# A change to a kernel

A Trainium2 kernel in raw Bass. Each change is traced through the code before it is run; then its result is given, and at the end why.

## The inputs

From the reference program:

~~~python
kernel_name = 'mk_decoder_postln_d2_seqx_r8_8a3c34'
~~~

The reference program's inputs, by name, type and shape:

~~~text
x: float32 [16, 128, 128]
ctx_2048: float32 [16, 128, 256]
mask_BxS2_fk1: float32 [16, 128]
L0_attn_norm_w: float32 [4, 128]
L0_attn_norm_b: float32 [4, 128]
L0_attn_in_proj_w: float32 [4, 512, 128]
L0_attn_conv_w: float32 [4, 256, 4]
L0_attn_conv_b: float32 [4, 256]
L0_attn_x_proj_w: float32 [4, 40, 256]
L0_attn_dt_proj_w: float32 [4, 256, 8]
L0_attn_dt_proj_b: float32 [4, 256]
L0_attn_A_log: float32 [4, 256, 16]
L0_attn_D: float32 [4, 256]
L0_attn_out_proj_w: float32 [4, 128, 256]
L0_attn_normf_w: float32 [128]
L0_attn_normf_b: float32 [128]
L0_xattn_W_src: float32 [256, 256]
L0_xattn_b_src: float32 [256]
L0_xattn_W_tgt: float32 [128, 128]
L0_xattn_b_tgt: float32 [128]
L0_xattn_W_out: float32 [128, 256]
L0_xattn_b_out: float32 [128]
L0_ffn_wqkv: float32 [2, 128, 1536]
L0_ffn_q_scale: float32 [2, 64]
L0_ffn_k_scale: float32 [2, 64]
L0_ffn_wo: float32 [2, 512, 128]
L0_ffn_ln_g: float32 [2, 128]
L0_ffn_ln_b: float32 [2, 128]
L0_ffn_w1: float32 [2, 128, 682]
L0_ffn_b1: float32 [2, 682]
L0_ffn_w2: float32 [2, 341, 128]
L0_ffn_b2: float32 [2, 128]
L1_attn_w_attn: float32 [384, 128]
L1_attn_b_attn: float32 [384]
L1_attn_w_proj: float32 [128, 128]
L1_attn_b_proj: float32 [128]
L1_xattn_Wq: float32 [128, 1024]
L1_xattn_Wkv: float32 [256, 2048]
L1_xattn_null_kv: float32 [2, 64]
L1_xattn_Wout: float32 [1024, 128]
L1_xattn_ln_scale: float32 [128]
L1_xattn_ln_bias: float32 [128]
L1_ffn_ln_g: float32 [128]
L1_ffn_ln_b: float32 [128]
L1_ffn_w1: float32 [512, 128]
L1_ffn_w2: float32 [128, 512]
~~~

## The kernel

This version passes the check below. Parts that the changes do not touch are left out, as marked.

~~~python
from contextlib import ExitStack
import numpy as np
import concourse.bass as bass
from concourse import mybir
ALU = mybir.AluOpType
ACT = mybir.ActivationFunctionType
F32 = mybir.dt.float32
BF16 = mybir.dt.bfloat16
U16 = mybir.dt.uint16
U32 = mybir.dt.uint32
AX = mybir.AxisListType
P = 128
NB = 16
T = 128
C = 128
BANK = 512
QB = 4
QT = QB * T
SEM_BASE = 140
NEG = -1e30
ML = 4
MD = 256
MC = MD // P
DS = 16
# ... lines 25 to 38 left out
TINY = 2.0 ** -6
def quadratic():
    quad = 1.0 / 3 - 3.0 / 8 * TINY
# ... lines 42 to 44 left out
class Scope:
    def __init__(self, nc, ctx, tag):
        self.nc, self.ctx, self.tag = nc, ctx, tag
        self.nums = []
    def sb(self, name, shape, dt=F32):
        return self.ctx.enter_context(self.nc.sbuf_tensor(f"{self.tag}_{name}", shape, dt))
    def banks(self, name="ps"):
        return self.ctx.enter_context(self.nc.psum_tensor(f"{self.tag}_{name}", [P, 8, BANK], F32))
    def sem(self, name):
        num = SEM_BASE + len(self.nums)
        self.nums.append(num)
        return self.ctx.enter_context(self.nc.semaphore(f"{self.tag}_{name}", num=num))
    def barrier(self):
        self.nc.all_engine_barrier(sems_to_clear=range(self.nums[0], self.nums[-1] + 1))
class Chain:
    def __init__(self, eng, sem):
        self.eng, self.sem, self.n = eng, sem, 0
    def link(self, ins):
        self.n += 1
        ins.then_inc(self.sem, 1)
        self.eng.wait_ge(self.sem, self.n)
# ... lines 66 to 83 left out
class Weights:
    def __init__(self, nc, ctx, tag, w_dram, rows_dram=None):
        self.tag, self.w_dram, self.rows_dram = tag, w_dram, rows_dram
        self.W = ctx.enter_context(nc.sbuf_tensor(tag + "_W", [P, w_dram.shape[1]], F32))
        if rows_dram is not None:
            self.rows = ctx.enter_context(nc.sbuf_tensor(tag + "_rows", [P, rows_dram.shape[0], C], F32))
        self.loaded = ctx.enter_context(nc.semaphore(tag + "_weights_loaded"))
    def start(self, sp):
        sp.dma_start(self.W[:, :], self.w_dram).then_inc(self.loaded, 16)
        if self.rows_dram is not None:
            sp.dma_start(self.rows[:, :, :], self.rows_dram.partition_broadcast(P)).then_inc(self.loaded, 16)
    def wait(self, eng):
        eng.wait_ge(self.loaded, 16 if self.rows_dram is None else 32)
class Resident:
    def __init__(self, nc, ctx, tag, src, view=None):
        self.src = src
        self.tile = ctx.enter_context(nc.sbuf_tensor(tag, [P] + list(src.shape[1:]), F32))
        self.loaded = ctx.enter_context(nc.semaphore(tag + "_in"))
    def start(self, sp):
        sp.dma_start(self.tile[tuple(slice(None) for _ in self.src.shape)], self.src).then_inc(self.loaded, 16)
    def wait(self, eng):
        eng.wait_ge(self.loaded, 16)
class Masks:
    def __init__(self, nc, ctx, mask_t, mask_r):
        self.mask_t, self.mask_r = mask_t, mask_r
        self.col = ctx.enter_context(nc.sbuf_tensor("mask_col", [P, NB], F32))
        self.row = ctx.enter_context(nc.sbuf_tensor("mask_row", [P, NB * T], F32))
        self.loaded = ctx.enter_context(nc.semaphore("mask_in"))
    def start(self, sp):
        sp.dma_start(self.col[:, :], self.mask_t).then_inc(self.loaded, 16)
        sp.dma_start(self.row[:, :], self.mask_r.partition_broadcast(P)).then_inc(self.loaded, 16)
    def wait(self, eng):
        eng.wait_ge(self.loaded, 32)
class Keys:
    NQ, NC = NB // QB, 8
    def __init__(self, nc, ctx, weights, context, stage):
        self.weights, self.context = weights, context
        self.dram = nc.dram_tensor("keys_dram", [self.NQ, self.NC, P, QT], F32)
        self.stage = stage[:, :, :].rearrange("p b c -> p (b c)").rearrange("p (s t) -> p s t", t=QT)
        self.SLOTS = NB * C // QT
        self.stored = ctx.enter_context(nc.semaphore("keys_stored"))
        self.items = [(n, c) for n in range(self.NQ) for c in range(self.NC)]
    def product(self, pe, bank, i, kc):
        n, c = self.items[i]
        wk = self.weights.tile[:, :].rearrange("p (k n) -> p k n", k=2)
        return pe.matmul(bank, wk[:, kc, c * P:(c + 1) * P], self.context.tile[:, kc, n * QT:(n + 1) * QT], start=(kc == 0), stop=(kc == 1))
    def keep(self, act, bank, i):
        if i >= self.SLOTS:
            act.wait_ge(self.stored, 16 * (i - self.SLOTS + 1))
        return act.copy(self.stage[:, i % self.SLOTS, :], bank)
    def store(self, sp, i):
        n, c = self.items[i]
# ... lines 136 to 147 stand in the diff
        tok = (n * QB + b) * T
        for kc in range(2):
            ins = pe.matmul(bank, self.context.tile[:, kc, tok:tok + T], wv[:, kc, half * BANK:(half + 1) * BANK], start=(kc == 0), stop=(kc == 1))
        return ins
# ... lines 152 to 157 stand in the diff
        sb = lambda n, shape: ctx.enter_context(nc.sbuf_tensor("null_" + n, shape, F32))
        self.nk, self.nv, self.wqn, self.qn = sb("k", [P, dh]), sb("v", [P, dh + 1]), sb("wqn", [P, H]), sb("qn", [P, H * dh])
        self.loaded = ctx.enter_context(nc.semaphore("null_in"))
    def start(self, sp):
        sp.dma_start(self.nk[:, :], self.nk_dram.partition_broadcast(P)).then_inc(self.loaded, 16)
        sp.dma_start(self.nv[:, 0:self.dh], self.nv_dram.partition_broadcast(P)).then_inc(self.loaded, 16)
    def wait(self, eng):
        eng.wait_ge(self.loaded, 32)
    def project(self, dve, chain):
        by_head = lambda t: t.rearrange("p (h d) -> p h d", h=self.H)
        chain.link(dve.memset(self.nv[:, self.dh:self.dh + 1], 1.0))
        chain.link(dve.tensor_tensor(by_head(self.qn[:, :]), by_head(self.weights.W[:, 0:self.H * self.dh]),
                                     bc(self.nk[:, :].unsqueeze(1), [P, self.H, self.dh]), ALU.mult))
        chain.link(dve.tensor_reduce(self.wqn[:, :], by_head(self.qn[:, :]), AX.X, ALU.add))
class KeyHalves:
    def __init__(self, nc, ctx, keys):
        self.keys = keys
        self.tile = ctx.enter_context(nc.sbuf_tensor("key_halves", [P, 16, QT], F32))
        self.loaded = [ctx.enter_context(nc.semaphore(f"key_halves_in{n}")) for n in range(Keys.NQ)]
        self.halves = self.tile[:, :, :].rearrange("p (c e) t -> p c e t", e=2)
    def load(self, sp, n, c):
        for e in range(2):
            rows = slice(64 * e, 64 * e + 64)
            sp.dma_start(self.tile[rows, 2 * c + e, :], self.keys.dram[n, c, rows, :]).then_inc(self.loaded[n], 16)
    def start(self, sp):
        for c in range(Keys.NC):
            self.load(sp, 0, c)
    def wait(self, eng, n=0):
        eng.wait_ge(self.loaded[n], 32 * Keys.NC)
# ... lines 187 to 189 left out
def load_constants(nc, k, x, cst):
    with ExitStack() as ctx:
        s = Scope(nc, ctx, "c")
        loaded, cast = s.sem("loaded"), s.sem("cast")
        stage = s.sb("stage", [P, 3 * P])
        with nc.Block() as block:
            @block.sync
            def _(sp):
                sp.dma_start(k["X"][:, :, :], x).then_inc(loaded, 16)
                sp.dma_start(k["ident"][:, :], cst["mats"][:, 0:P]).then_inc(loaded, 16)
                sp.dma_start(k["shift"][:, :], cst["mats"][:, P:2 * P]).then_inc(loaded, 16)
                sp.dma_start(stage[:, :], cst["mats"][:, 2 * P:5 * P]).then_inc(loaded, 16)
            @block.vector
            def _(dve):
# ... lines 204 to 206 left out
                dve.wait_ge(loaded, 64)
                dve.tensor_copy(k["identb"][:, :], k["ident"][:, :]).then_inc(cast, 1)
                dve.tensor_copy(k["masks"][:, :], stage[:, :]).then_inc(cast, 1)
                dve.tensor_copy(k["R"][:, :, :], k["X"][:, :, :]).then_inc(cast, 1)
        s.barrier()
def mamba_phase(nc, k, w_dram, taps_dram, first_weights, next_weights, side, x):
    R, ident, neghalf = k["R"], k["ident"], k["neghalf"]
    NQ = NB // QB
# ... lines 215 to 218 left out
    SLOTS = 4
    STEPS = 2 * MC
    NC = DS // 2
    H_SLOTS = 6
    rows_dram = nc.dram_tensor("m_rows_dram", [2, 2 * DS, QT], F32)
    with ExitStack() as ctx:
# ... lines 225 to 271 left out
        row_of = lambda g, which: rows[:, g // STEPS % SLOTS, which, (g // MC % 2) * QT:(g // MC % 2 + 1) * QT]
        rows_in = [q[f"rows_in{slot}"] for slot in range(SLOTS)]
# ... lines 274 to 286 left out
                 24: [("series", 1), ("pick", 0)], 25: [("add", 0), ("pick", 1)], 26: [("add", 1)], 27: [("dtu", 1)], 28: [("dtt", 0)], 29: [("dttc", 0)], 30: [("dtu", 0)]}
        GATE = 8
        BACK = {3: 3, 6: 5, 8: 12, 11: 14, 14: 25}
        back_of = lambda g: g % MC == 1 and g % NK // MC in BACK
        backs = lambda g: sum(1 for e in range(g + 1) if back_of(e))
        order = {}
        def numbered(items):
# ... lines 294 to 300 stand in the diff
            return ps[:, RING_BANKS[(n - 1) % 2], :]
        def given(eng, n):
            eng.wait_ge(q["a_done"], n)
            return ring_bank(n)
        held = [None]
        layer_slot = lambda j: (j + 1) // NQ % 2
        def ahead_tensor(pe, ar, w, i, j, to, three):
# ... lines 308 to 313 left out
            elif w == "in":
                pe.wait_ge(q["a_used"], taken("turn", 0, j))
                pe.matmul(ar.fill(pe), inw[layer_slot(j)][:, MD + i * P:MD + (i + 1) * P], hT[:, :, 3:], start=True, stop=True).then_inc(q["a_done"], 1)
            elif w == "conv":
# ... lines 318 to 323 left out
            elif w == "side":
                if j < 0:
                    pe.wait_ge(q["dt_ready"], -MC * j)
                if i == 0:
                    first_weights[0].wait(pe)
                    first_weights[1].wait(pe)
                held[0] = ar.fill(pe)
                side.product(pe, held[0], i, 0)
            elif w == "side2":
                side.product(pe, held[0], i, 1).then_inc(q["a_done"], 1)
            elif w == "bt":
# ... lines 335 to 339 left out
            elif w == "dtt":
# ... lines 341 to 354 left out
        def ahead_scalar(act, w, i, j, to, three, quad):
# ... lines 356 to 370 left out
            elif w == "keep":
                side.keep(act, given(act, taken("side", i, j)), i).then_inc(q["a_used"], 1)
# ... lines 373 to 417 left out
        def ahead_vector(dve, ch, w, i, j, to, three, quad, first=False):
# ... lines 419 to 435 left out
            elif w == "add":
# ... lines 437 to 439 left out
            elif w == "dtu" and i == 0:
                dve.wait_ge(q["dt_ready"], MC * j + 1)
                dve.wait_ge(q["a_used"], taken("conv", 4, j))
                if not first:
# ... lines 444 to 453 left out
        def load_ahead(sp, layer):
            sp.dma_start(Wp[:, layer % 2, :], w_dram[bass.ds(layer, 1), :, 0:M_WP].rearrange("l p w -> (l p) w")).then_inc(q["w_loaded"], 16)
            sp.dma_start(taps[:, :, :, :], taps_dram[bass.ds(layer, 1), :, :, :].rearrange("l c k e -> (l c) k e").partition_broadcast(P)).then_inc(q["w_loaded"], 16)
        def load_rows(sp, chunk, half):
            pair = 2 * (chunk % (DS // 2))
            src = rows_dram[half, :, :].rearrange("(k n) t -> k n t", k=2)[:, pair:pair + 2, :].rearrange("k n t -> k (n t)")
            sp.dma_start(rows[:, chunk % SLOTS, :, :], src.partition_broadcast(P)).then_inc(rows_in[chunk % SLOTS], 16)
        def rows_there(eng, g):
            chunk = g // STEPS
            if chunk >= 2:
                eng.wait_ge(rows_in[chunk % SLOTS], 16 * (chunk // SLOTS + (chunk % SLOTS >= 2)))
        def rows_free(sp, chunk):
            sp.wait_ge(q["dbu0_done"], DS // NC * (chunk - SLOTS + 1))
            last = STEPS * (chunk - SLOTS + 1)
            sp.wait_ge(q["dbu1_done"], last // MC - backs(last - 1))
            sp.wait_ge(q["hc_done"], STEPS * (chunk - SLOTS + 1))
        def stage_rows(sp, half):
            sp.dma_start(rows_dram[half, :, :], v[0:2 * DS, :]).then_inc(q["staged"], 16)
        numbered([(w, i, 0) for w, i in in_order if fills(w, i)])
        def all_layers():
            QUADS = ML * NQ
            ahead = QUADS - 1
            END = QUADS * NK
            schedule = {}
            for j in range(ahead):
# ... lines 479 to 485 stand in the diff
                tags.append(tag)
                kept_at.append(NK * f + SIDE_TURNS.get(t, t + 2))
                schedule.setdefault(NK * f + t, []).append(("side", i, tag))
                schedule.setdefault(NK * f + t + 1, []).insert(0, ("side2", i, tag))
                last = schedule.setdefault(kept_at[-1], [])
                last.insert(len(last) if t == 13 else 0, ("keep", i, tag))
# ... lines 492 to 498 left out
            with nc.Block(no_gpsimd_drain=True) as block:
                @block.sync
                def _(sp):
                    def load_late(layer):
                        sp.dma_start(Ws[:, :], w_dram[bass.ds(layer, 1), :, M_WP:M_W].rearrange("l p w -> (l p) w")).then_inc(q["ws_loaded"], 16)
                    load_late(0)
                    put = 0
                    for chunk in range(2, QUADS * NC):
                        f, m = divmod(chunk, NC)
# ... lines 508 to 510 left out
                        layer, quad = divmod(f, NQ)
                        if quad == 1 and m == 1 and layer < ML - 1:
# ... lines 513 to 516 left out
                        if quad == 0 and m == 7 and layer:
                            sp.wait_ge(q["a_used"], projected(f - 1))
                            load_late(layer)
                        if quad == 1 and m == 0 and layer == ML - 1:
                            for w in next_weights:
                                w.start(sp)
                        if chunk >= SLOTS:
                            rows_free(sp, chunk)
                        load_rows(sp, chunk, f % 2)
                        while put < len(kept_at) and kept_at[put] <= STEPS * (chunk - SLOTS + 1):
                            sp.wait_ge(q["a_used"], taken("side", put, tags[put]))
                            side.store(sp, put)
                            put += 1
                        if m == NC - 1 and f < ahead:
# ... lines 531 to 533 left out
                    for i in range(put, len(kept_at)):
                        sp.wait_ge(q["a_used"], taken("side", i, tags[i]))
                        side.store(sp, i)
                    side.wait(sp)
                    sp.dma_start(k["X"][:, :, :], x).then_inc(q["x_back"], 16)
                    for w in next_weights:
                        w.wait(sp)
# ... lines 541 to 623 left out
                def _(act):
# ... lines 625 to 637 left out
                    def scaled(g):
                        f, n = g // NK, g % NK // MC
                        slot = backs(g) % 2
# ... lines 641 to 696 left out
        with nc.Block(no_gpsimd_drain=True) as block:
            @block.sync
            def _(sp):
# ... lines 700 to 706 left out
                for slot in range(2):
                    sp.wait_ge(rows_in[slot], 16)
# ... lines 709 to 740 left out
class Ring:
    def __init__(self, ps, banks, done, used):
        self.ps, self.banks, self.done, self.used, self.n = ps, banks, done, used, 0
# ... lines 744 to 748 left out
    def take(self, eng):
        self.n += 1
        eng.wait_ge(self.done, self.n)
# ... lines 752 to 757 left out
def att_tensor(pe, q, ps, a, H, dh, G, mask, score_banks=(0, 1, 6), others=None, before_scores=None, before_values=None):
    NS = len(score_banks)
    def scores(h):
        bank = ps[:, score_banks[h % NS], :]
# ... lines 762 to 778 left out
    def weighted(h):
        g, slot = h % G, (h // G) % 2
# ... lines 781 to 785 left out
        bank = ps[:, O_BANKS[slot], 0:QB * G * (dh + 1)].rearrange("p (b g d) -> p b g d", b=QB, g=G)
# ... lines 787 to 801 left out
def att_scalar(act, q, ps, a, H, scale, width, others=None):
# ... lines 803 to 816 left out
def att_vector(dve, chain, q, ps, a, H, dh, G, null=None, score_banks=(0, 1, 6), others=None):
# ... lines 818 to 854 left out
def att_buffers(s, H, dh, G, width=T, own=True):
# ... lines 856 to 861 left out
class Ternary:
    def __init__(self, weights, R):
        self.W = weights.W
        flat = R[:, :, :].rearrange("p b c -> p (b c)")
        self.scaled = flat[:, 0:2 * QH]
        self.wb = flat[:, 2 * QH:3 * QH].bitcast(BF16).rearrange("p (w n) -> p w n", w=2)
        self.norm = flat[:, 3 * QH + 8:3 * QH + 10]
        self.part, self.gam, self.rgam = (flat[:, 3 * QH + 2 * i:3 * QH + 2 * i + 2] for i in range(3))
# ... lines 870 to 882 left out
def attention_phase(nc, k, d, kind):
    X, ident, neghalf = k["X"], k["ident"], k["neghalf"]
    H, dh, G = dict(cross0=(8, 16, 4), causal=(16, 8, 8), cross1=(16, 64, 1))[kind]
    scale = float(dh) ** -0.5
    HD = H * dh
    NC = HD // P
    KC = 1 if kind == "causal" else 2
# ... lines 890 to 895 left out
    with ExitStack() as ctx:
        s = Scope(nc, ctx, kind)
        W, rows = d["weights"].W, d["weights"].rows
        a = att_buffers(s, H, dh, G, width, kind != "cross1")
# ... lines 900 to 902 left out
        kT = s.sb("kT", [P, QT]) if kind != "cross1" else None
# ... lines 904 to 908 left out
        if kind == "cross0":
            mneg = s.sb("mneg", [P, QT], BF16)
        if kind == "cross1":
            a["kz"] = d["keys"].tile
# ... lines 913 to 915 left out
        names = ATT_SEMS + ("loaded init dve_step pool_step mv_ready rstd_ready xq_ready a_done a_used d_done d_used "
# ... lines 917 to 920 left out
        wk = W[:, o_k:o_k + KC * HD].rearrange("p (k n) -> p k n", k=KC) if kind != "cross1" else None
        wv = W[:, o_v:o_v + KC * HD].rearrange("p (k n) -> p k n", k=KC)
        wo = W[:, o_o:o_o + NO * C].rearrange("p (k n) -> p k n", k=NO)
        if kind != "cross1":
# ... lines 925 to 928 left out
        if kind == "cross1":
            a_ring = lambda: Ring(ps, (6, 7), q["a_done"], q["a_used"])
            def schedule(quad, now, before):
                work = {h: [] for h in range(-1, H + 1)}
                if now:
                    work[-1] += [("x", 0)]
                if before:
                    work[-1] += [("y", 0)]
                if now:
# ... lines 938 to 947 stand in the diff
                return order, work, {w: n + 1 for n, w in enumerate(order)}
        def run(quad, now, before, more=False):
            norms = (2 if kind == "cross1" else 1) if before else 0
            if kind == "cross1":
                order, work, at = schedule(quad, now, before)
                a["vo"] = d["values"].tile[:, quad % Values.NQ, :, :, :] if now else None
                null["at"] = lambda h: at[("n", 0)]
            with nc.Block(no_gpsimd_drain=True) as block:
                ahead = [] if before else d["ahead"]
                if kind == "cross1" and more or ahead:
                    @block.sync
                    def _(sp):
# ... lines 960 to 969 stand in the diff
                    for b in range(QB):
                        for c in range(NO):
                            left = xT if kind == "cross0" and c == 0 else a["oT"][:, c - (NO - NC), :]
                            ins = pe.matmul(bank[:, b * C:(b + 1) * C], left[:, b * T:(b + 1) * T], wo[:, c, :], start=(c == 0), stop=(c == NO - 1))
                    return ins
                if kind == "cross1":
                    @block.tensor
                    def _(pe):
                        ar = a_ring()
                        def do(w):
# ... lines 980 to 990 left out
                            if w[0] == "x":
                                pe.wait_ge(q["xq_ready"], 1)
                                for b in range(QB):
                                    ins = pe.transpose(bank[:, b * T:(b + 1) * T], xq[:, b, :], ident[:, :])
                            elif w[0] == "q":
                                ins = pe.matmul(bank, wq[:, c * P:(c + 1) * P], xT[:, :], start=True, stop=True)
# ... lines 997 to 1004 stand in the diff
                            ins.then_inc(q["a_done"], 1)
                        def projections(h):
                            for w in work[h]:
                                do(w)
                        def before_scores(h):
                            if h % 2 == 0:
# ... lines 1011 to 1018 left out
                    def _(act):
                        ar = a_ring()
                        def projections(h):
                            for w in work[h]:
                                if w[0] == "y":
                                    continue
                                bank, c = ar.take(act), w[1]
                                if w[0] == "x":
                                    ins = act.copy(xT[:, :], bank)
                                elif w[0] == "q":
# ... lines 1029 to 1036 stand in the diff
                        projections(-1)
                        if now:
                            att_scalar(act, q, ps, a, H, scale, width, projections)
                            projections(H)
                else:
                    @block.tensor
                    def _(pe):
# ... lines 1044 to 1053 left out
                        keys = lambda kc: d["ctx"].tile[:, kc, quad * QT:(quad + 1) * QT] if KC == 2 else xT[:, :]
                        if kind == "causal":
                            pe.wait_ge(q["a_used"], 1)
                        kring = dr if kind == "cross0" else ar
                        bank = kring.fill(pe)
                        for kc in range(KC):
                            ins = pe.matmul(bank, wk[:, kc, :], keys(kc), start=(kc == 0), stop=(kc == KC - 1))
# ... lines 1061 to 1064 left out
                        for b in range(QB):
                            for kc in range(KC):
                                ins = pe.matmul(bank[:, b * C:(b + 1) * C], keys(kc)[:, b * T:(b + 1) * T], wv[:, kc, :], start=(kc == 0), stop=(kc == KC - 1))
# ... lines 1068 to 1070 left out
                        if kind == "cross0":
# ... lines 1072 to 1093 left out
                def _(pool):
# ... lines 1095 to 1108 left out
                    else:
                        if kind == "causal" and not before:
                            d["keys"].clear(pool).then_inc(q["zeroed"], 1)
# ... lines 1112 to 1114 left out
                def _(dve):
# ... lines 1116 to 1122 left out
                    if now:
                        dve.tensor_copy(xq[:, :, :], X[:, bass.ds(quad * QB, QB), :]).then_inc(q["xq_ready"], 1)
# ... lines 1125 to 1194 left out
                    def others(h):
                        if kind == "cross1" and not before:
                            weights_rounded(h)
                        if kind == "causal" and not before and h == 4:
                            d["null"].wait(dve)
# ... lines 1200 to 1215 left out
def join_phase(nc, k, tag, normf_dram=None, values=None, ahead=()):
    X, R, neghalf = k["X"], k["R"], k["neghalf"]
    NQ = NB // QB
    own = normf_dram is not None
    first = NQ if own else 0
    with ExitStack() as ctx:
# ... lines 1222 to 1227 left out
        q = {n: s.sem(n) for n in "loaded dve_step pool_step mv_ready rstd_ready normed weighed joined side_done side_used ones_ready".split()}
        ps = s.banks()
        quad = lambda a, n: a[:, n * QB:(n + 1) * QB]
# ... lines 1231 to 1233 left out
        with nc.Block(no_gpsimd_drain=True) as block:
            @block.sync
            def _(sp):
                if own:
                    sp.dma_start(nf[:, :, :], normf_dram.partition_broadcast(P)).then_inc(q["loaded"], 16)
                    sp.wait_ge(q["loaded"], 16)
                for w in ahead:
                    w.start(sp)
                for w in ahead:
                    w.wait(sp)
            @block.tensor
            def _(pe):
                ring = Ring(ps, tuple(range(8)), q["side_done"], q["side_used"])
                if values is not None:
                    for n, b, half in values.items:
                        values.product(pe, ring.fill(pe), n, b, half).then_inc(q["side_done"], 1)
            @block.scalar
            def _(act):
                ring = Ring(ps, tuple(range(8)), q["side_done"], q["side_used"])
                if values is not None:
                    for n, b, half in values.items:
                        values.keep(act, ring.take(act), n, b, half).then_inc(q["side_used"], 1)
            @block.vector
            def _(dve):
# ... lines 1258 to 1262 left out
                for w, n in order:
# ... lines 1264 to 1272 left out
                    else:
                        normed(n, first + n, tiles(t, n), tiles(X, n)).then_inc(q["joined"], 1)
            @block.gpsimd
            def _(pool):
                step = 0
                if values is not None:
                    pool.memset(values.tile[:, :, :, :, values.dh:values.dh + 1], 1.0).then_inc(q["ones_ready"], 1)
                def power(at):
                    ln_rstd(pool, QB, quad(mv, at), quad(rstd, at), neghalf, 1e-5, q["mv_ready"], at + 1, q["pool_step"], step, q["rstd_ready"])
                for w, n in order:
# ... lines 1283 to 1285 left out
                    elif w == "A":
                        if n == 0:
                            pool.wait_ge(q["loaded"], 16)
                        pool.wait_ge(q["normed"], n + 1)
                        step += 1
                        pool.tensor_tensor(quad(t, n), quad(t, n), bc(nf[:, 0:1, :], [P, QB, C]), ALU.mult).then_inc(q["pool_step"], 1)
                        pool.wait_ge(q["pool_step"], step)
                        pool.tensor_tensor(quad(t, n), quad(t, n), bc(nf[:, 1:2, :], [P, QB, C]), ALU.add).then_inc(q["weighed"], 1)
# ... lines 1294 to 1301 left out
def local_phase(nc, k, w_dram, rows_dram, rot_dram, ahead):
    X, R, ident, neghalf, shift = k["X"], k["R"], k["ident"], k["neghalf"], k["shift"]
    H, dh, HD = FH, FD, FH * FD
    NC = HD // P
    NQ = NB // QB
# ... lines 1307 to 1309 left out
    with ExitStack() as ctx:
# ... lines 1311 to 1350 left out
        half = dh // 2
        tok = lambda b: slice(b * T, (b + 1) * T)
# ... lines 1353 to 1401 left out
        with nc.Block(no_gpsimd_drain=True) as block:
            @block.sync
            def _(sp):
                sp.dma_start(rot[:, :, :], rot_dram).then_inc(q["rot_loaded"], 16)
                for l in range(FL):
                    sp.dma_start(rows[:, l, :], rows_dram[l, :].partition_broadcast(P)).then_inc(q["rot_loaded"], 16)
                    sp.dma_start(Wq[:, l, :], w_dram[l, :, 0:F_WO]).then_inc(q[f"qkv{l}_loaded"], 16)
                    if l == 0:
                        sp.dma_start(part(F_WO, NC * C), w_dram[l, :, F_WO:F_W1]).then_inc(q["wo_loaded"], 16)
                        sp.dma_start(part(F_W1, F_W - F_W1), w_dram[l, :, F_W1:F_W]).then_inc(q["mlp_loaded"], 16)
# ... lines 1412 to 1415 left out
                sp.dma_start(part(F_WO, NC * C), w_dram[1, :, F_WO:F_W1]).then_inc(q["wo_loaded"], 16)
# ... lines 1417 to 1419 left out
                sp.dma_start(part(F_W1, F_W - F_W1), w_dram[1, :, F_W1:F_W]).then_inc(q["mlp_loaded"], 16)
                for w in ahead:
                    w.wait(sp)
# ... lines 1423 to 1428 left out
            def _(pe):
                def scores(p):
# ... lines 1431 to 1437 left out
                    for b in range(QB):
                        for e in range(2):
                            side = slice(e * dh, (e + 1) * dh)
# ... lines 1441 to 1554 left out
            def _(act):
# ... lines 1556 to 1563 left out
                def keep(t, w, key):
                    i = 2 * t + w
                    bank = from_a(act, (key, t))
                    if i >= 4:
                        act.wait_ge(q["a_done"], a_at["Tk" if w else "Tq", t - 2])
                    act.copy(raw[:, i % 4, :], bank).then_inc(q["raw_ready"], 1)
                    if i >= 2:
                        act.wait_ge(q["ss_ready"], i - 1)
                    act.activation(sq[:, i % 2, :], bank, ACT.Square).then_inc(q["a_used"], 1)
                def columns(t, key, out):
# ... lines 1574 to 1577 left out
                    act.copy(out[:, n % 2, :, tok(b)], bank).then_inc(q["a_used"], 1)
                for g in range(FIRST, LAST):
# ... lines 1580 to 1611 left out
                    if p is not None:
                        bank = from_a(act, ("O", p))
                        if p % NC == 0 and p:
                            act.wait_ge(q["d_done"], d_at["W", p // NC - 1])
                        act.copy(oT[:, p % NC, :], bank).then_inc(q["a_used"], 1)
# ... lines 1617 to 1623 left out
            def _(pool):
                steps = [0]
                def swapped(i, l):
# ... lines 1627 to 1633 left out
                    pool.tensor_tensor(o[:, :, half:dh], r[:, :, 0:half], bc(sn[:, half:dh].unsqueeze(1), [P, H, half]), ALU.mult).then_inc(q["turned_ready"], 1)
# ... lines 1635 to 1658 left out
            def _(dve):
# ... lines 1660 to 1695 left out
                for l in range(FL):
                    for w in range(2):
                        sc = rows[:, l, w * dh:(w + 1) * dh]
                        dve.tensor_tensor(tab[:, l, 2 * w, :], rot[:, 2 * w, :], sc, ALU.mult).then_inc(q["tab_ready"], 1)
                        dve.tensor_tensor(tab[:, l, 2 * w + 1, 0:half], rot[:, 2 * w + 1, 0:half], sc[:, half:dh], ALU.mult).then_inc(q["tab_ready"], 1)
                        dve.tensor_tensor(tab[:, l, 2 * w + 1, half:dh], rot[:, 2 * w + 1, half:dh], sc[:, 0:half], ALU.mult).then_inc(q["tab_ready"], 1)
# ... lines 1702 to 1771 left out
def abs_quantile(nc, k, s, tag, a, n, buf, small, ones, ps, parts, table=None, spare=None):
# ... lines 1773 to 1780 left out
    W = 256
# ... lines 1782 to 1789 left out
    with nc.Block(no_gpsimd_drain=True) as block:
        @block.tensor
        def _(pe):
            for i in range(rounds):
# ... lines 1794 to 1798 left out
                pe.matmul(ranks[:, 0:1], ones["half"][:, :], small["signs"][:, :], start=False, stop=True).then_inc(q["summed"], 1)
# ... lines 1800 to 1823 left out
        def _(dve):
# ... lines 1825 to 1827 left out
            def total_of(values, scale):
                for at, width in zip(starts, parts):
                    at = slice(at, at + width)
                    dve.tensor_scalar(flags[:, at], values[:, at], scale, cand[:, 0:1], ALU.mult, ALU.is_lt).then_inc(q["masked"], 1)
# ... lines 1832 to 1893 left out
def quantised_mlp_phase(nc, k, ternary, out):
    X, ident, neghalf = k["X"], k["ident"], k["neghalf"]
    N1, N2 = NB * T, QHC * NB * T
    with ExitStack() as ctx:
# ... lines 1898 to 1902 left out
        NQ = NB // QB
# ... lines 1904 to 1906 left out
        G = s.sb("G", [P, QHC, N1])
# ... lines 1908 to 1967 left out
        with nc.Block(no_gpsimd_drain=True) as block:
            @block.vector
            def _(dve):
# ... lines 1971 to 1978 left out
                for n in range(NQ):
                    for c in range(QHC):
                        dve.wait_ge(q["h_used"], n * QHC + c + 1)
                        tok = slice(n * QT, (n + 1) * QT)
                        dve.tensor_scalar(hi[:, c, tok], magnitude_halves(G[:, c, tok]), 0x7FFF, None, ALU.bitwise_and).then_inc(q["hi_ready"], 1)
# ... lines 1984 to 2001 left out
        with nc.Block(no_gpsimd_drain=True) as block:
            @block.vector
            def _(dve):
# ... lines 2005 to 2007 left out
                def clipped(n):
                    tok = slice(n * QT, (n + 1) * QT)
# ... lines 2010 to 2042 left out
            def _(pe):
                ring = Ring(ps, tuple(range(8)), q["o_done"], q["o_used"])
                for n in range(NQ):
                    pe.wait_ge(q["quantised"], n + 1)
                    bank = ring.fill(pe)
                    for b in range(QB):
                        tok = (n * QB + b) * T
                        for c in range(QHC):
                            ins = pe.matmul(bank[:, b * C:(b + 1) * C], gq[:, c, tok:tok + T], w2[:, c, :], start=(c == 0), stop=(c == QHC - 1))
                    ins.then_inc(q["o_done"], 1)
            @block.sync
            def _(sp):
                for n in range(NB // QB):
                    sp.wait_ge(q["xq_ready"], n + 1)
                    sp.dma_start(out[:, n * QB:(n + 1) * QB, :], X[:, n * QB:(n + 1) * QB, :]).then_inc(q["stored"], 16)
                sp.wait_ge(q["stored"], 16 * (NB // QB))
def program(nc, ins, out):
    with ExitStack() as ctx:
        sb = lambda n, shape, dt=F32: ctx.enter_context(nc.sbuf_tensor(n, shape, dt))
        k = dict(
            X=sb("X", [P, NB, C]), R=sb("R", [P, NB, C]), ident=sb("ident", [P, P]), shift=sb("shift", [P, P]),
            identb=sb("identb", [P, P], BF16), masks=sb("masks", [P, 3 * P], BF16),
            neghalf=sb("neghalf", [P, 32]), vertex=sb("vertex", [P, 1]), tiny=sb("tiny", [P, 1]),
        )
        load_constants(nc, k, ins["x"], ins)
        with ExitStack() as middle:
            context = Resident(nc, middle, "context", ins["ctx"])
            with ExitStack() as early:
# ... lines 2071 to 2077 stand in the diff
            causal = Weights(nc, middle, "wa", ins["ca_w"], ins["ca_rows"])
            mlp = Weights(nc, middle, "wq", ins["q_w"])
            cross1 = Weights(nc, middle, "w1", ins["c1_w"], ins["c1_rows"])
# ... lines 2081 to 2087 stand in the diff
            attention_phase(nc, k, dict(weights=cross1, ahead=[], values=values, keys=halves, null=null, ternary=ternary), "cross1")
        quantised_mlp_phase(nc, k, ternary, out)
def head_rows(H, dh):
    return (np.arange(P)[:, None] // dh == np.arange(H)[None, :]).astype(np.float32)
def chunked(a):
    return a.reshape(-1, P, a.shape[1]).transpose(1, 0, 2).reshape(P, -1)
def layouts(i):
# ... lines 2095 to 2114 left out
    d["mamba_taps"] = i["L0_attn_conv_w"].reshape(ML, MC, P, 4).transpose(0, 1, 3, 2)
# ... lines 2116 to 2121 left out
    d["mamba_w"] = w
    d["normf"] = np.stack([i["L0_attn_normf_w"], i["L0_attn_normf_b"]])
    d["ctx"] = i["ctx_2048"].transpose(2, 0, 1).reshape(2, P, NB * T).transpose(1, 0, 2)
# ... lines 2125 to 2171 left out
    ins = {n: nc.dram_tensor(f"in_{n}", a.shape, mybir.dt.from_np(a.dtype), kind="ExternalInput").ap() for n, a in arrays.items()}
# ... lines 2173 to 2176 left out
~~~

## The check

Each version is built for the chip and then run in the instruction-level simulator with its race detector on. The run must end, and the outputs must be finite and agree with the reference within bounds. A version can fail by a data race, a semaphore race, a deadlock, NaN or inf, wrong values, a read of memory that it has not written, or a refusal by the build. The simulator fills memory that was never written with NaN and refuses most reads of bytes that still belong to an earlier tile.

## Change 1, to the kernel above

~~~diff
--- before.py
+++ after.py
@@ -136,12 +136,43 @@
         sp.dma_start(self.dram[n, c, :, :], self.stage[:, i % self.SLOTS, :]).then_inc(self.stored, 16)
     def wait(self, eng):
         eng.wait_ge(self.stored, 16 * len(self.items))
+class KeysThenValues:
+    def __init__(self, nc, ctx, keys, w_dram):
+        self.keys, self.w_dram = keys, w_dram
+        self.dram = nc.dram_tensor("values_dram", [2, P, QB, 1024], F32)
+        self.loaded = ctx.enter_context(nc.semaphore("value_weights_in"))
+        self.values = [(n, b, half) for n in range(2) for b in range(QB) for half in range(2)]
+        self.items = keys.items + self.values
+        self.first = len(keys.items)
+    def product(self, pe, bank, i, kc):
+        if i < self.first:
+            return self.keys.product(pe, bank, i, kc)
+        if i == self.first and kc == 0:
+            pe.wait_ge(self.loaded, 16)
+        n, b, half = self.values[i - self.first]
+        wv = self.keys.weights.tile[:, :].rearrange("p (k n) -> p k n", k=2)
+        tok = ((Values.NQ + n) * QB + b) * T
+        return pe.matmul(bank, self.keys.context.tile[:, kc, tok:tok + T], wv[:, kc, half * BANK:(half + 1) * BANK], start=(kc == 0), stop=(kc == 1))
+    def keep(self, act, bank, i):
+        return self.keys.keep(act, bank, i)
+    def store(self, sp, i):
+        if i < self.first:
+            self.keys.store(sp, i)
+        else:
+            n, b, half = self.values[i - self.first]
+            sp.dma_start(self.dram[n, :, b, half * BANK:(half + 1) * BANK], self.keys.stage[:, i % self.keys.SLOTS, :]).then_inc(self.keys.stored, 16)
+        if i == self.first - 1:
+            self.keys.wait(sp)
+            sp.dma_start(self.keys.weights.tile[:, :], self.w_dram[:, 1024:3072]).then_inc(self.loaded, 16)
+    def wait(self, eng):
+        eng.wait_ge(self.keys.stored, 16 * len(self.items))
 class Values:
     NQ = 2
-    def __init__(self, nc, ctx, weights, context, H, dh):
-        self.weights, self.context, self.H, self.dh = weights, context, H, dh
+    def __init__(self, nc, ctx, weights, context, H, dh, dram):
+        self.weights, self.context, self.H, self.dh, self.dram = weights, context, H, dh, dram
         self.tile = ctx.enter_context(nc.sbuf_tensor("values", [P, self.NQ, QB, H, dh + 1], F32))
         self.items = [(n, b, half) for n in range(self.NQ) for b in range(QB) for half in range(2)]
+        self.loaded = ctx.enter_context(nc.semaphore("values_in"))
     def product(self, pe, bank, n, b, half):
         at = self.H * self.dh
         wv = self.weights.W[:, at:3 * at].rearrange("p (k n) -> p k n", k=2)
@@ -152,6 +183,12 @@
     def keep(self, act, bank, n, b, half):
         per = BANK // self.dh
         return act.copy(self.tile[:, n % self.NQ, b, half * per:(half + 1) * per, 0:self.dh], bank.rearrange("p (h d) -> p h d", d=self.dh))
+    def load(self, sp, n):
+        for b in range(QB):
+            src = self.dram[n - self.NQ, :, b, :].rearrange("p (h d) -> p h d", d=self.dh)
+            sp.dma_start(self.tile[:, n % self.NQ, b, :, 0:self.dh], src).then_inc(self.loaded, 16)
+    def wait(self, eng, n):
+        eng.wait_ge(self.loaded, 16 * QB * (n - self.NQ + 1))
 class NullKey:
     def __init__(self, nc, ctx, weights, nk, nv, H, dh):
         self.weights, self.nk_dram, self.nv_dram, self.H, self.dh = weights, nk, nv, H, dh
@@ -294,7 +331,7 @@
             for item in items:
                 order[item] = len(order) + 1
         SIDE_WAITS = 27
-        SIDE_TURNS = {9: 11, 27: 29}
+        SIDE_TURNS = {9: 11, 13: 15, 27: 29}
         fills = lambda w, i: w in ("turn", "in", "xp", "bt", "dtp", "dtt", "side") or (w == "conv" and i % 4 == 0)
         taken = lambda w, i, j: order[w, i, j]
         def ring_bank(n):
@@ -479,7 +516,8 @@
                 for turn in sorted(AHEAD):
                     at = turn if j or turn > GATE else (turn - min(AHEAD)) * (GATE + 2) // (GATE - min(AHEAD))
                     schedule.setdefault(NK * j + at, []).extend((w, i, j) for w, i in AHEAD[turn])
-            places = [(f, t) for f in range(QUADS) for t in (SIDE_TURNS if f < QUADS - 1 else (9, 13, 16)) if f or t == SIDE_WAITS]
+            places = [(f, t) for f in range(QUADS) for t in (SIDE_TURNS if f < QUADS - 1 else (9, 13, 16, 19, 22, 25)) if f or t == SIDE_WAITS]
+            del places[Keys.NQ * Keys.NC]
             kept_at, tags = [], []
             for i, (f, t) in enumerate(places[:len(side.items)]):
                 tag = -(f + 1) if t == SIDE_WAITS and f < ahead else 0
@@ -938,10 +976,6 @@
                     work[-1] += [("n", 0), ("q", 0)]
                     for c in range(1, NC):
                         work[2 * c - 2] += [("q", c)]
-                    if Values.NQ <= quad + 1 < NB // QB:
-                        for b in range(QB):
-                            for half in range(2):
-                                work[2 * (2 * b + half) % H + (b >= 2)] += [("v", b, half)]
                     for c in range(NC):
                         work[min(2 * c + 5, H)] += [("o", c)]
                 order = [w for h in range(-1, H + 1) for w in work[h] if w[0] != "y"]
@@ -960,10 +994,14 @@
                         for w in ahead:
                             w.start(sp)
                         if kind == "cross1" and more:
+                            if quad + 1 >= Values.NQ:
+                                d["values"].load(sp, quad + 1)
                             for c in range(NC):
                                 sp.wait_ge(q["scores_done"], 2 * c + 2)
                                 d["keys"].load(sp, quad + 1, c)
                             d["keys"].wait(sp, quad + 1)
+                            if quad + 1 >= Values.NQ:
+                                d["values"].wait(sp, quad + 1)
                         for w in ahead:
                             w.wait(sp)
                 def project_out(pe, bank):
@@ -997,8 +1035,6 @@
                             elif w[0] == "n":
                                 for b in range(QB):
                                     ins = pe.matmul(bank[:, b * H:(b + 1) * H], xT[:, b * T:(b + 1) * T], wqn[:, :], start=True, stop=True)
-                            elif w[0] == "v":
-                                ins = d["values"].product(pe, bank, quad + 1, *w[1:])
                             else:
                                 for b in range(QB):
                                     ins = pe.transpose(bank[:, b * T:(b + 1) * T], a["osb"][:, b, c * P:(c + 1) * P], ident[:, :])
@@ -1029,8 +1065,6 @@
                                     ins = act.copy(a["qT"][:, c, :], bank)
                                 elif w[0] == "n":
                                     ins = act.copy(null["scores"][:, :, :], bank[:, 0:QB * H].rearrange("p (b h) -> p b h", b=QB))
-                                elif w[0] == "v":
-                                    ins = d["values"].keep(act, bank, quad + 1, *w[1:])
                                 else:
                                     ins = act.copy(a["oT"][:, c, :], bank)
                                 ins.then_inc(q["a_used"], 1)
@@ -2071,7 +2105,8 @@
                 cross0 = Weights(nc, early, "w0", ins["c0_w"], ins["c0_rows"])
                 key_weights = Resident(nc, early, "wk", ins["c1_k"])
                 keys = Keys(nc, early, key_weights, context, k["X"])
-                mamba_phase(nc, k, ins["mamba_w"], ins["mamba_taps"], [context, key_weights], [cross0], keys, ins["x"])
+                side = KeysThenValues(nc, early, keys, ins["c1_w"])
+                mamba_phase(nc, k, ins["mamba_w"], ins["mamba_taps"], [context, key_weights], [cross0], side, ins["x"])
                 masks = Masks(nc, early, ins["mask_t"], ins["mask_r"])
                 join_phase(nc, k, "mj", ins["normf"], ahead=[masks])
                 attention_phase(nc, k, dict(weights=cross0, ahead=[], ctx=context, masks=masks), "cross0")
@@ -2081,7 +2116,7 @@
             null = NullKey(nc, middle, cross1, ins["nk"], ins["nv"], 16, 64)
             ternary = Ternary(mlp, k["R"])
             local_phase(nc, k, ins["f_w"], ins["f_rows"], ins["f_rot"], [causal, mlp, cross1, null])
-            values = Values(nc, middle, cross1, context, 16, 64)
+            values = Values(nc, middle, cross1, context, 16, 64, side.dram)
             halves = KeyHalves(nc, middle, keys)
             join_phase(nc, k, "fj", values=values)
             attention_phase(nc, k, dict(weights=causal, ahead=[halves], keys=halves, null=null), "causal")
~~~

### Trace

1. Hunks in order.
 - H1: `KeysThenValues` is added. It makes DRAM `values_dram` [2,128,4,1024] and semaphore `value_weights_in`, and reuses `keys.stage`, `keys.stored` and the key weight tile.
 - H1 and H2: `Values` takes `dram`, semaphore `values_in`, `load` and `wait`.
 - H3: `SIDE_TURNS` gains `13: 15`.
 - H4: `places` grows and one entry is deleted.
 - H5, H7, H8: the "v" work leaves schedule, PE and ACT in cross1.
 - H6: SP in cross1 loads and waits for values.
 - H9 and H10: `side` goes to `mamba_phase`, and `side.dram` goes to `Values`.

2. Does the number of places match the items? Keys give 4*8 = 32 and values 2*4*2 = 16, so 48. `QUADS` = 4*4 = 16. Quad 0 admits only t = 27: 1 place. Quads 1 to 14 give 3 each: 42. Quad 15 gives 6. The total is 49, and `del places[Keys.NQ * Keys.NC]` removes index 32, leaving 48. Quad f starts at index 1+3(f-1), so quad 11 holds 31, 32, 33, and the removed place is (11,13). Item 31 sits at (11,9) and item 32 at (11,27). Every item has a turn.

3. Weight reload. PE reads the tile for item 31 at turns 9 and 10, ACT keeps it at 11, and SP's store follows `sp.wait_ge(q["a_used"], taken("side", put, tags[put]))`. That chain puts the last key product before the reload. `self.keys.wait(sp)` asks 16*32 = 512, exactly the 32 key stores. The new bytes are `w_dram[:, 1024:3072]`, 2048 columns, matching the columns that `Values.product` names as `W[:, at:3 * at]` with at = 1024. The tile viewed with k=2 gives 1024 columns per kc, as keys already use it. Item 32's first matmul follows `pe.wait_ge(self.loaded, 16)`, one DMA's full count; later value products follow on PE.

4. Can that PE wait deadlock with SP? With `NK` = 32 (16 states by MC = 2, agreeing with `NC` = 8 chunks of `STEPS` = 4), kept_at[31] = 352+11 = 363. Store 31 needs 4*(chunk-3) >= 363, so chunk 94. SP's `rows_free` there asks `hc_done` 364, work up to step 363. Item 32 blocks PE at 352+27 = 379. Rows for step 379 are chunk 94, issued before the store. So SP reaches the reload using work that precedes PE's block, and the reload itself waits only on stores. No cycle here.

5. Stage slots. `SLOTS` = 2048/512 = 4, and keep i waits `16 * (i - self.SLOTS + 1)`. Both store branches increment `keys.stored`, and `i % SLOTS` runs across both kinds. Item 32 waits 16*29. In the last quad kept_at is 491, 495, 498, 501, 504, 507 for items 42 to 47. The loop's last chunk, 127, reaches 4*124 = 496, so items 42 and 43 are stored inside it and 44 to 47 in the tail loop. Keep 46 (504) needs stores 0..42, and store 42 is issued at chunk 126, after step 491. Keep 47 (507) needs 0..43, and store 43 is issued at chunk 127 after step 495. Both come before, so ACT is not stuck.

6. Does one semaphore over several stores blur slot reuse? The Trainium skill's DMA page says two DMAs in flight on one semaphore can fill each other's count. A keep that waits 16*(i-3) could be met by partial counts of later stores only if store i-4 lagged more than a quad (32 steps) behind in the middle of the run. In the last quad, store 43's successors 44 to 46 are spaced about 3 steps apart, so the margin is thinner. Store 42 is issued near step 492 and reused at 504. This is a thin margin in principle; counts from one issuing queue that land whole and in turn would meet it correctly. It remains a small risk.

7. Ring order with the new turn 13. `side` is appended at 13, `side2` goes first at 14, and keep is appended at the end of turn 15 by `last.insert(len(last) if t == 13 else 0, ...)`. Previously only quad 15 used t = 13, and the `ahead` loop places nothing there; now quads 1 to 14 mix it with AHEAD work. Could a bank be taken out of fill order in the two-bank ring? The AHEAD turns 13 to 15 and the numbering are left out, so this cannot be settled. Numbers come from `order`, keyed by item, and the special case for 13 places the keep after that turn's other work. Nothing printed contradicts the order.

8. End of mamba: `side.wait(sp)` asks 16*48 = 768 before X is reloaded, so the stage is free and every value row has landed in DRAM before any later load. The side methods that mamba calls in printed lines (`product`, `keep`, `store`, `wait`, `items`) all exist.

9. Value indexing. Item (n,b,half) uses token (2+n)*4+b and stores to `dram[n,:,b,half*512...]`. `load(sp, n)` reads `dram[n-2,:,b,:]` as 16 heads of 64, and writes `tile[:, n%2, b, :, 0:64]`, shape [128,16,64] on both sides. The columns match `keep`, which puts 8 heads per half. Column 64 keeps its 1.0 from the pool memset in the "fj" join. Each DMA issues 128*16 short runs, 128 per engine, well under 65,535.

10. Slot reuse in cross1. Run 1 loads quad 2 into slot 0, which PE read in run 0. There is no explicit wait in the new SP lines. Is there an order? `pe.wait_ge(q["xq_ready"], 1)` and SP's `scores_done` counts restart each run, and `a_ring` restarts at n = 0, so the scope's semaphores must be cleared between runs, which is `Scope.barrier`, an all-engine barrier. The call is in a left-out line, but the counts require it. Run 2 loads quad 3 into slot 1, read in run 1: the same order.

11. Availability: SP ends run 1 with `d["values"].wait(sp, 2)`, 16*4*1 = 64, and run 2 with 128. `values_in` lies outside the scope's own list, so it is not cleared. PE's reads in the next run follow the barrier.

12. Removed "v" work: PE and ACT iterate the same `work`, and `at` is recomputed from `order`. Quads 0 and 3 already ran without "v", so the shorter list has a consistent numbering. No space grows in SBUF; `values_dram` is DRAM, and `side` stays a live Python name after `early` closes.

13. Weighing: counts, shapes, columns and waits close. The riskiest new access is the overwrite of the key weights, closed by the `a_used` wait before store 31 and by `pe.wait_ge(self.loaded, 16)`. Turn 13 among hidden AHEAD work is the remaining doubt, with deadlock or a race as its likely shape. The forecast is a pass.

Verdict before the run: it passes the check (chance of passing: 73 in 100).

### Result

The version failed with a semaphore race.

~~~text
SemaphoreRace: Activation (I-9127) waits for semaphore $103 keys_stored >= 688, which can be met by SP (I-938) (incremented it to 688) and also by SP (I-948) (incremented it to 736): on hardware the wait may pass after either.
~~~

## Trying a fix

Step 6 found it. Activation's `keys_stored >= 688` is 16*43, `keep` of item 46. SP's I-938 is store 42 (688); I-948 is store 45 (736), reached through the added last-quad turns. Each store must follow its predecessor's completion; `KeysThenValues.store` covers both branches.

~~~diff
--- before.py
+++ after.py
@@ -157,4 +157,6 @@
         return self.keys.keep(act, bank, i)
     def store(self, sp, i):
+        if i:
+            sp.wait_ge(self.keys.stored, 16 * i)
         if i < self.first:
             self.keys.store(sp, i)
~~~

With the wait for 16*i, store i starts only after stores 0 to i-1 have landed, so every uncounted increment follows the counted ones, for item 47 as well. The count is exact, and SP waits only for stores already issued, so no cycle arises. The remaining risk is a fault in a later phase, such as the value loads of cross1, which this stop may have hidden. A pass is likely. Chance of passing: 84 in 100.

The patched version passed the check.

The pass confirms that ordering the stores ends the race and that nothing later fails this check; the patched version was not run on a chip. The patch cures the fault but adds more order than needed, giving up the overlap between stores in different slots. "Each store must follow its predecessor's completion" is too strong: one semaphore per slot would also do, with the waits that count all the stores changed to match.

## Why change 1 failed

Where DMAs share one completion semaphore, an increment that a wait does not count is safe when it is ordered after the wait or after the increments that the wait counted. Here the later stores were ordered after neither. The Trainium skill's DMA page gives the mechanism: DMAs in flight on one semaphore can fill each other's count, and completion is not FIFO per issuing engine. By that page a chip is exposed too: the copy could overwrite slot 2 while store 42 still reads it (not run).

Before the change the last keep was 31, at step 498. It counted stores up to 27, issued a quad earlier, and stores 28 to 30 came inside the loop behind `rows_free`. That spacing likely spared it.

The trace in hindsight. Step 6 went wrong, so "Step 6 found it" in the try says too much. It quoted the right hazard, one semaphore over several stores, and found the thin spot: store 42 issued near step 492, its slot reused at 504. It then closed on "counts from one issuing queue that land whole and in turn would meet it correctly". That assumes FIFO completion, which the DMA page it had just cited denies, and it treated an ordering question as one of margin.

Step 5 tested the same waits only for deadlock: stores 42 and 43 being issued in time says nothing about which increments meet the count.

Step 13 then said that the "waits close", which this one did not, and left its remaining doubt on turn 13, which the patched version keeps unchanged.

The check was available in print: for keep 46, list every store that may be issued before the wait and is not held until store 42 has landed. `(9, 13, 16, 19, 22, 25)` puts keep 45 at 501, and the tail loop issues store 45 on `a_used` alone, so 43, 44 and 45 can all add to the count. The other counts recomputed here, 48 places, chunk 94 and 512 for the reload, hold.

To carry over. When a change adds or tightens the spacing of DMAs that share one completion semaphore, check for each wait on it which DMAs that it does not count may be issued before it passes. If any of them is not ordered after the increments that the wait counts, the count does not prove that the intended one landed.
